# A change to a kernel

A Trainium2 kernel in Tile for eight cores. Each change is traced through the code before it is run; then its result is given, and at the end why.

## The inputs

From the reference program:

~~~python
kernel_name = 'mk_flamingo_gated_d1_seqx_r4_0e3946'
~~~

The reference program's inputs, by name, type and shape, before any split over the cores:

~~~text
x: bfloat16 [4, 512, 512]
ctx_2048: bfloat16 [4, 512, 512]
g_xattn: bfloat16 [1]
g_ffn: bfloat16 [1]
L0_ffn_gate_w: bfloat16 [16, 512]
L0_ffn_gate_b: bfloat16 [16]
L0_ffn_w1: bfloat16 [16, 352, 512]
L0_ffn_b1: bfloat16 [16, 352]
L0_ffn_w2: bfloat16 [16, 512, 352]
L0_ffn_b2: bfloat16 [16, 512]
L0_ffn_w3: bfloat16 [16, 352, 512]
L0_ffn_b3: bfloat16 [16, 352]
L0_ffn_ws1: bfloat16 [704, 512]
L0_ffn_bs1: bfloat16 [704]
L0_ffn_ws2: bfloat16 [512, 704]
L0_ffn_bs2: bfloat16 [512]
L0_ffn_ws3: bfloat16 [704, 512]
L0_ffn_bs3: bfloat16 [704]
~~~

## The kernel

This version passes the check below.

~~~python
import math
import concourse.bass as bass
from concourse import mybir
from concourse.masks import make_identity
A = mybir.AluOpType
F = mybir.ActivationFunctionType
X = mybir.AxisListType.X
BF = mybir.dt.bfloat16
F32 = mybir.dt.float32
U32 = mybir.dt.uint32
GROUPS = [list(range(8))]
CORES = ("core_a", "core_b", "hbm")
VELT = float(2**20 + 1)
SUBN = float(1.5 * 2**14)
def input_shard_spec():
    return {
        "x": (("core_a", "core_b"), "hbm", None),
        "ctx_2048": (("core_a", "core_b"), None, None),
        "L0_ffn_w1": (CORES, None, None),
        "L0_ffn_w2": (CORES, None, None),
        "L0_ffn_w3": (CORES, None, None),
        "L0_ffn_b1": (CORES, None),
        "L0_ffn_b3": (CORES, None),
    }
def body(nc, tc, ins, env):
    P, W, H, U, PS, bank = (env[n] for n in ("P", "W", "H", "U", "PS", "bank"))
    xs, cs, gt, gw, gb, b2e, br, wr, raw2 = (env[n] for n in ("xs", "cs", "gt", "gw", "gb", "b2e", "br", "wr", "raw2"))
    ident, ones16, iota16, cst, rstd, out, NT = (env[n] for n in ("ident", "ones16", "iota16", "cst", "rstd", "out", "NT"))
    def ks(k):
        return slice(128 * k, 128 * k + 128)
    x1 = P.tile([128, 2, 512], F32, name="x1")
    xT = P.tile([128, 2, 2, 4, 64], BF, name="xT")
    XT = [[P.tile([128, 8, 4, 64], BF, name="XT%d%d" % (t, i)) for i in range(2)] for t in range(2)]
    CB = [P.tile([128, 8, 2, 128], BF, name="CB%d" % t) for t in range(2)]
    gT = P.tile([128, 4, 16], BF, name="gT")
    biasT = P.tile([128, 16], F32, name="biasT")
    wq = P.tile([128, 4, 512], BF, name="wq")
    WT = P.tile([128, 8, 2, 4, 128], BF, name="WT")
    W2 = P.tile([128, 8, 512], BF, name="W2")
    tg = P.tile([128, 2], F32, name="tg")
    T = {}
    def x_stats(tt, center=True):
        s6 = W.tile([128, 6], F32, tag="s6", name="s6")
        nc.vector.bn_stats(s6[:], xs[:, tt, :])
        mv = P.tile([128, 2], F32, name="mvx%d" % tt)
        nc.vector.bn_aggr(mv[:], s6[:])
        ng = P.tile([128, 1], F32, name="ng%d" % tt)
        nc.vector.tensor_scalar(ng[:], mv[:, 0:1], -1.0, None, A.mult)
        T["rs", tt], T["ng", tt] = rstd(mv, "x%d" % tt), ng
        if center:
            x_center(tt)
    def x_center(tt):
        ng = T["ng", tt]
        xc = T["xc", tt] = P.tile([128, 512], F32, name="xc%d" % tt)
        nc.scalar.activation(xc[:], xs[:, tt, :], F.Identity, bias=ng[:, 0:1])
    def x_amax(tt):
        a4 = T["a4", tt] = P.tile([128, 4], F32, name="a4_%d" % tt)
        nc.vector.tensor_reduce(a4[:], T["xc", tt][:].rearrange("p (k d) -> p k d", d=128), X, A.max,
                                apply_absolute_value=True)
    def x_floor(tt):
        dq = T["dq", tt] = P.tile([128, 4], F32, name="dq%d" % tt)
        nc.vector.tensor_scalar(dq[:], T["a4", tt][:], T["rs", tt][:, 0:1], 1e-4, A.mult, A.max)
    def x_scales(tt):
        rs, dq = T["rs", tt], T["dq", tt]
        nc.vector.tensor_scalar(dq[:], dq[:], 1.0 / 448.0, None, A.mult)
        s4 = T["s4", tt] = P.tile([128, 4], F32, name="s4_%d" % tt)
        nc.vector.reciprocal(s4[:], dq[:])
        nc.vector.tensor_scalar(s4[:], s4[:], rs[:, 0:1], None, A.mult)
    def x_v(tt):
        v = T["vx", tt] = P.tile([128, 512], F32, name="vx%d" % tt)
        for k in range(4):
            nc.scalar.activation(v[:, ks(k)], T["xc", tt][:, ks(k)], F.Copy, scale=T["s4", tt][:, k:k + 1])
    def rnd1(v, key):
        d = T["d", key] = H.tile([128, 512], F32, tag="d", name="d")
        nc.vector.scalar_tensor_tensor(d[:], v[:], VELT, v[:], A.mult, A.subtract)
    def rnd2(v, key):
        q = T["q", key] = P.tile([128, 512], BF, name="q" + key)
        nc.vector.scalar_tensor_tensor(q[:], v[:], VELT, T["d", key][:], A.mult, A.subtract)
    def rnd3(key):
        q = T["q", key]
        nc.vector.tensor_scalar(q[:], q[:], SUBN, SUBN, A.add, A.subtract)
        return q
    def round_fp8(v, key):
        rnd1(v, key)
        rnd2(v, key)
        return rnd3(key)
    def x_deq(tt):
        q = rnd3("x%d" % tt)
        q2 = T["q2", tt] = P.tile([128, 512], BF, name="q2x%d" % tt)
        dq = T["dq", tt]
        if tt == 0:
            for k in range(4):
                nc.scalar.activation(q2[:, ks(k)], q[:, ks(k)], F.Copy, scale=dq[:, k:k + 1])
        else:
            nc.gpsimd.tensor_tensor(q2[:].rearrange("p (k d) -> p k d", d=128),
                                    q[:].rearrange("p (k d) -> p k d", d=128),
                                    dq[:].unsqueeze(2).to_broadcast([128, 4, 128]), A.mult)
    def x_turn_mm(tt):
        pt = T["xt", tt] = bank("b", BF)
        for k in range(4):
            nc.tensor.transpose(pt[:, ks(k)], T["q2", tt][:, ks(k)], ident[:])
    def x_turn_evac(tt):
        xqt = T["xq", tt] = P.tile([128, 512], BF, name="xqt%d" % tt)
        nc.scalar.activation(xqt[:], T["xt", tt][:, 0:512], F.Copy)
    def x_turn(tt):
        x_turn_mm(tt)
        x_turn_evac(tt)
    def up_weights(j, act=True, tag="a"):
        m = 64 if j == 7 else 128
        pt = bank(tag, BF)
        pv = pt[:].rearrange("p (w k h) -> p w k h", w=2, k=4)
        for w, nm in enumerate(("w1", "w3")):
            raw = wr[nm][0]
            for k in range(4):
                nc.tensor.transpose(pv[:, w, k, 0:m], raw[0:m, j, ks(k)], ident[0:m, 0:m])
        T["wt", j] = pv
        if act:
            up_evac(j)
    def up_evac(j, act=True):
        m = 64 if j == 7 else 128
        if act:
            nc.scalar.activation(WT[:, j, :, :, 0:m], T["wt", j][:, :, :, 0:m], F.Copy)
        else:
            nc.vector.tensor_copy(WT[:, j, :, :, 0:m], T["wt", j][:, :, :, 0:m])
    def down_weights(j, tag="b"):
        pt = T["w2", j] = bank(tag, BF)
        for i in range(2):
            c0 = 128 * (j + i)
            m = min(128, 960 - c0)
            for k in range(4):
                nc.tensor.transpose(pt[0:m, 512 * i + 128 * k:512 * i + 128 * k + 128],
                                    raw2[:, k, c0:c0 + m], ident[:])
    def down_evac(j):
        pt = T["w2", j]
        if j == 6:
            nc.vector.tensor_copy(W2[:, 6, :], pt[:, 0:512])
            nc.vector.tensor_copy(W2[0:64, 7, :], pt[0:64, 512:1024])
        else:
            nc.vector.tensor_copy(W2[:, j:j + 2, :].rearrange("p j d -> p (j d)"), pt[:])
    def att_mm(tt, nbs):
        pa = bank("b")
        T["pa", tt, min(nbs) // 2] = pa
        for nb in nbs:
            for k in range(4):
                nc.tensor.matmul(pa[:, ks(nb % 2)], T["xq", tt][:, ks(k)], wq[:, k, ks(nb)],
                                 start=(k == 0), stop=(k == 3), skip_group_check=True)
    def att_x1(tt, i):
        sl = slice(256 * i, 256 * i + 256)
        if i == 0:
            T["s12", tt] = P.tile([128, 2, 6], F32, name="s12_%d" % tt)
        nc.vector.scalar_tensor_tensor(x1[:, tt, sl], T["pa", tt, i][:, 0:256], tg[:, 0:1], xs[:, tt, sl], A.mult, A.add)
        nc.vector.bn_stats(T["s12", tt][:, i, :], x1[:, tt, sl])
    def ln2(tt):
        mv = T["mv2", tt] = P.tile([128, 2], F32, name="mvy%d" % tt)
        nc.vector.bn_aggr(mv[:], T["s12", tt][:].rearrange("p n s -> p (n s)"))
        if tt == 0:
            rs = T["rs2", tt] = P.tile([128, 1], F32, name="rsy0")
            nc.scalar.activation(rs[:], mv[:, 1:2], F.Ln, bias=cst[:, 0:1])
            nc.scalar.activation(rs[:], rs[:], F.Exp, scale=-0.5)
        else:
            T["rs2", tt] = rstd(mv, "y%d" % tt)
    def ln2_x(tt, i):
        if i == 0:
            T["xn", tt] = P.tile([128, 512], BF, name="xn%d" % tt)
        hf = slice(256 * i, 256 * i + 256)
        nc.vector.tensor_scalar(T["xn", tt][:, hf], x1[:, tt, hf], T["mv2", tt][:, 0:1], T["rs2", tt][:, 0:1],
                                A.subtract, A.mult)
    def ln2_turn(tt, i):
        pt = bank("b", BF)
        for k in range(2):
            nc.tensor.transpose(pt[:, ks(k)], T["xn", tt][:, ks(2 * i + k)], ident[:])
        pv = pt[:, 0:256].rearrange("p (k c n) -> p c k n", k=2, c=2)
        for c in range(2):
            o = xT[:, tt, c, 2 * i:2 * i + 2, :]
            if i == 0:
                nc.scalar.activation(o, pv[:, c, :, :], F.Copy)
            else:
                nc.vector.tensor_copy(o, pv[:, c, :, :])
    def gather(tt):
        for c in range(2):
            dst = XT[tt][c]
            with tc.collective(replica_groups=GROUPS, shared_outs=[dst[:]], sems=1, stream="ag%d%d" % (tt, c)) as cc:
                (recv,) = cc.sems
                inc = cc.remote_dma_broadcast_einops(dst[:].rearrange("p r k n -> p r (k n)"),
                                                     xT[:, tt, c, :, :].rearrange("p k n -> p (k n)"),
                                                     remote_sem=recv, repeat="R p f -> S p R f")
                cc.wait_inc(recv, inc, acquire=[dst[:]])
    def logits(tt):
        pl = T["pl", tt] = bank("b")
        for c in range(2):
            for k in range(4):
                nc.tensor.matmul(pl[64 * c:64 * c + 64, 0:16], xT[:, tt, c, k, :], gT[:, k, :],
                                 start=(k == 0), stop=(k == 3))
        nm = P.tile([128, 1], F32, name="nm%d" % tt)
        nc.vector.tensor_reduce(nm[:], pl[:, 0:16], X, A.max, negate=True)
        ex = T["ex", tt] = P.tile([128, 16], F32, name="ex%d" % tt)
        sm = T["sm", tt] = P.tile([128, 1], F32, name="sm%d" % tt)
        if tt == 0:
            nc.scalar.activation(ex[:], pl[:, 0:16], F.Exp, bias=nm[:, 0:1], accum_out=sm[:])
        else:
            lg = P.tile([128, 16], F32, name="lg%d" % tt)
            nc.vector.tensor_scalar(lg[:], pl[:, 0:16], nm[:, 0:1], None, A.add)
            nc.gpsimd.tensor_tensor(ex[:], cst[:, 2:18], lg[:], A.pow)
    def choose_a(tt):
        ex, sm = T["ex", tt], T["sm", tt]
        if tt == 1:
            nc.vector.tensor_reduce(sm[:], ex[:], X, A.add)
        rc = W.tile([128, 1], F32, tag="rc", name="rc")
        nc.vector.reciprocal(rc[:], sm[:])
        bi = W.tile([128, 16], F32, tag="bi", name="bi")
        nc.vector.scalar_tensor_tensor(bi[:], ex[:], rc[:, 0:1], gb[:], A.mult, A.add)
        m8 = W.tile([128, 8], F32, tag="m8", name="m8")
        nc.vector.max(m8[:], bi[:])
        T["m8", tt], T["bi", tt], T["rc", tt] = m8, bi, rc
    def choose_b(tt):
        ex, m8, bi, rc = T["ex", tt], T["m8", tt], T["bi", tt], T["rc", tt]
        i8 = W.tile([128, 8], U32, tag="i8", name="i8")
        nc.vector.max_index(i8[:], m8[:], bi[:])
        f8 = W.tile([128, 8], F32, tag="f8", name="f8")
        nc.vector.tensor_copy(f8[:], i8[:])
        oh = W.tile([128, 16, 6], F32, tag="oh", name="oh")
        nc.vector.tensor_tensor(oh[:], iota16[:].unsqueeze(2).to_broadcast([128, 16, 6]),
                                f8[:, 0:6].unsqueeze(1).to_broadcast([128, 16, 6]), A.is_equal)
        mk = W.tile([128, 16], F32, tag="mk", name="mk")
        nc.vector.tensor_reduce(mk[:], oh[:], X, A.add)
        cb = T["cb", tt] = P.tile([128, 17], BF, name="cb%d" % tt)
        nc.vector.memset(cb[:, 16:17], 1.0)
        nc.vector.scalar_tensor_tensor(cb[:, 0:16], ex[:], rc[:, 0:1], mk[:], A.mult, A.mult)
    def spread(tt):
        cb = T["cb", tt]
        cbr = P.tile([128, 16, 128], BF, name="cbr%d" % tt)
        for g in range(4):
            pc = bank("b")
            for e in range(4):
                nc.tensor.matmul(pc[:, ks(e)], cb[:, 4 * g + e:4 * g + e + 1].to_broadcast([128, 128]), ident[:],
                                 start=True, stop=True, skip_group_check=True)
            o = cbr[:, 4 * g:4 * g + 4, :].rearrange("p e n -> p (e n)")
            if g % 2 == 0:
                nc.scalar.activation(o, pc[:], F.Copy)
            else:
                nc.vector.tensor_copy(o, pc[:])
        with tc.collective(replica_groups=GROUPS, shared_outs=[CB[tt][:]], sems=1, stream="aa%d" % tt) as cc:
            (recv,) = cc.sems
            inc = cc.remote_dma_broadcast_einops(
                CB[tt][:].rearrange("p r e n -> p r (e n)"),
                cbr[:].rearrange("p (s e) n -> p s (e n)", e=2),
                remote_sem=recv, rearrange="R p S f -> S p R f")
            cc.wait_inc(recv, inc, acquire=[CB[tt][:]])
    def cb_turn(tt):
        pct = bank("b", BF)
        nc.tensor.transpose(pct[0:17, 0:128], T["cb", tt][:], ident[:])
        ct = T["ct", tt] = P.tile([17, 128], BF, name="ct%d" % tt)
        nc.vector.tensor_copy(ct[:], pct[0:17, 0:128])
    x_stats(0)
    am = P.tile([128, 16], BF, name="am")
    def c_amax(i):
        nc.vector.tensor_reduce(am[:, 8 * i:8 * i + 8],
                                cs[:, 2 * i:2 * i + 2, :].rearrange("p n (k d) -> p (n k) d", d=128),
                                X, A.max, apply_absolute_value=True)
    c_amax(0)
    x_amax(0)
    x_floor(0)
    c_amax(1)
    pcs = []
    for nb in range(3):
        pt = bank("b", BF)
        for k in range(4):
            nc.tensor.transpose(pt[:, ks(k)], cs[:, nb, ks(k)], ident[:])
        pcs.append(pt)
    up_weights(0)
    up_weights(1)
    pam = bank("a", BF)
    nc.tensor.transpose(pam[0:16, 0:128], am[:], ident[:])
    x_scales(0)
    mx16 = P.tile([16, 1], F32, name="mx16")
    nc.vector.tensor_reduce(mx16[:], pam[0:16, 0:128], X, A.max)
    dg = P.tile([16, 16], BF, name="dg")
    nc.vector.tensor_scalar(dg[:], ident[0:16, 0:16], mx16[:, 0:1], None, A.mult)
    pbm = bank("a")
    nc.tensor.matmul(pbm[:, 0:16], ones16[:], dg[:], start=True, stop=True)
    nc.scalar.activation(tg[:], gt[:], F.Exp, scale=2.0)
    x_v(0)
    dqw = P.tile([128, 16], F32, name="dqw")
    nc.vector.tensor_scalar(dqw[:], pbm[:, 0:16], 1e-6, 1.0 / 448.0, A.max, A.mult)
    sqw = P.tile([128, 16], F32, name="sqw")
    nc.vector.reciprocal(sqw[:], dqw[:])
    sqk = P.tile([128, 4], F32, name="sqk")
    nc.vector.tensor_scalar(sqk[:], sqw[:, 12:16], VELT, None, A.mult)
    c3 = cs[:, 3, :].rearrange("p (k d) -> p k d", d=128)
    pv = P.tile([128, 4, 128], F32, name="pv")
    pk = P.tile([128, 4, 128], F32, name="pk")
    pq = P.tile([128, 4, 128], BF, name="pq")
    nc.gpsimd.tensor_tensor(pv[:], c3, sqw[:, 12:16].unsqueeze(2).to_broadcast([128, 4, 128]), A.mult)
    nc.gpsimd.tensor_tensor(pk[:], c3, sqk[:].unsqueeze(2).to_broadcast([128, 4, 128]), A.mult)
    nc.gpsimd.tensor_tensor(pv[:], pk[:], pv[:], A.subtract)
    nc.gpsimd.tensor_tensor(pq[:], pk[:], pv[:], A.subtract)
    vc = {}
    def c_v(nb):
        vc[nb] = P.tile([128, 512], F32, name="vc%d" % nb)
        for k in range(4):
            nc.scalar.activation(vc[nb][:, ks(k)], pcs[nb][:, ks(k)], F.Copy,
                                 scale=sqw[:, 4 * nb + k:4 * nb + k + 1])
    def c_deq(nb, src, act):
        for k in range(4):
            sc = dqw[:, 4 * nb + k:4 * nb + k + 1]
            if act:
                nc.scalar.activation(wq[:, k, ks(nb)], src[:, ks(k)], F.Copy, scale=sc)
            else:
                nc.vector.tensor_scalar(wq[:, k, ks(nb)], src[:, ks(k)], sc, None, A.mult)
    c_v(0)
    c_v(1)
    c_v(2)
    rnd1(T["vx", 0], "x0")
    nc.vector.tensor_scalar(tg[:], tg[:], 1.0, None, A.add)
    nc.vector.reciprocal(tg[:], tg[:])
    nc.vector.tensor_scalar(tg[:], tg[:], -2.0, 1.0, A.mult, A.add)
    rnd2(T["vx", 0], "x0")
    x_deq(0)
    up_weights(2, None)
    x_turn_mm(0)
    up_weights(3, None)
    rnd1(vc[0], "c0")
    rnd1(vc[1], "c1")
    rnd2(vc[0], "c0")
    rnd2(vc[1], "c1")
    rnd3("c0")
    c_deq(0, T["q", "c0"], True)
    nc.vector.tensor_scalar(pq[:], pq[:], SUBN, SUBN, A.add, A.subtract)
    pt3 = bank("b", BF)
    for k in range(4):
        nc.tensor.transpose(pt3[:, ks(k)], pq[:, k, :], ident[:])
    rnd1(vc[2], "c2")
    rnd3("c1")
    nc.gpsimd.tensor_tensor(wq[:, :, ks(1)], T["q", "c1"][:].rearrange("p (k d) -> p k d", d=128),
                            dqw[:, 4:8].unsqueeze(2).to_broadcast([128, 4, 128]), A.mult)
    x_turn_evac(0)
    c_deq(3, pt3, True)
    rnd2(vc[2], "c2")
    rnd3("c2")
    c_deq(2, T["q", "c2"], False)
    pg = bank("b", BF)
    for k in range(4):
        nc.tensor.transpose(pg[:, 16 * k:16 * k + 16], gw[:, ks(k)], ident[0:16, 0:16])
    up_evac(2)
    att_mm(0, (0, 1))
    att_x1(0, 0)
    att_mm(0, (3, 2))
    att_x1(0, 1)
    up_evac(3)
    up_weights(4, None)
    up_weights(5, None)
    ln2(0)
    up_evac(4)
    nc.vector.tensor_copy(gT[:].rearrange("p k e -> p (k e)"), pg[:, 0:64])
    x_stats(1, False)
    down_weights(0, "a")
    down_weights(2, "a")
    down_weights(4, "b")
    ln2_x(0, 0)
    ln2_x(0, 1)
    ln2_turn(0, 0)
    ln2_turn(0, 1)
    gather(0)
    up_evac(5)
    logits(0)
    nc.scalar.preload_act_table_set("silu_and_others")
    pbt = bank("a", BF)
    nc.tensor.transpose(pbt[:, 0:16], br[:], ident[0:16, 0:16])
    down_evac(0)
    choose_a(0)
    down_evac(2)
    choose_b(0)
    nc.vector.tensor_copy(biasT[:], pbt[:, 0:16])
    up_weights(6, None, "b")
    down_weights(6, "b")
    down_evac(4)
    x_center(1)
    hl = P.tile([128, 2, 256], BF, name="hl")
    def loc(p, m):
        return p[0:m, 0:256].rearrange("p (t c n) -> p t c n", t=2, c=2)
    def local_up(j):
        m = 64 if j == 7 else 128
        p1, p3 = bank("a"), bank("a")
        for k in range(4):
            nc.tensor.matmul(loc(p1, m), WT[:, j, 0, k, 0:m], xT[:, :, :, k, :], start=(k == 0), stop=(k == 3))
        for k in range(4):
            nc.tensor.matmul(loc(p3, m), WT[:, j, 1, k, 0:m], xT[:, :, :, k, :], start=(k == 0), stop=(k == 3))
        s = H.tile([128, 512], BF, tag="s", name="s")
        nc.scalar.activation(s[0:m, 0:256], p1[0:m, 0:256], F.Silu, bias=biasT[0:m, j:j + 1])
        nc.vector.scalar_tensor_tensor(hl[0:m, j - 6, :], p3[0:m, 0:256], biasT[0:m, 8 + j:9 + j],
                                       s[0:m, 0:256], A.add, A.mult)
    def local_down(tt):
        pz = bank("b")
        sl = ks(tt)
        nc.tensor.matmul(pz[:], T["ct", tt][:], b2e[:], start=True, stop=False)
        nc.tensor.matmul(pz[:], hl[:, 0, sl], W2[:, 6, :], start=False, stop=False)
        nc.tensor.matmul(pz[:], hl[0:64, 1, sl], W2[0:64, 7, :], start=False, stop=True)
        nc.vector.scalar_tensor_tensor(x1[:, tt, :], pz[:], tg[:, 1:2], x1[:, tt, :], A.mult, A.add)
    og = P.tile([128, 2, 8, 512], BF, name="og")
    fo = P.tile([128, 2, 512], BF, name="fo")
    blocks = [(0, 0, 64), (0, 64, 64), (1, 0, 64), (1, 64, 48), (1, 112, 16)]
    last = len(blocks) - 1
    def r3(ap, nt):
        return ap.rearrange("p (r t) -> p r t", t=nt)
    def up(blk, j):
        tt, off, nt = blocks[blk]
        n = 8 * nt
        p1, p3 = bank("a"), bank("a")
        for k in range(4):
            nc.tensor.matmul(r3(p1[:, 0:n], nt), WT[:, j, 0, k, :], XT[tt][off // 64][:, :, k, off % 64:off % 64 + nt],
                             start=(k == 0), stop=(k == 3))
        for k in range(4):
            nc.tensor.matmul(r3(p3[:, 0:n], nt), WT[:, j, 1, k, :], XT[tt][off // 64][:, :, k, off % 64:off % 64 + nt],
                             start=(k == 0), stop=(k == 3))
        s = H.tile([128, 512], BF, tag="s", name="s")
        nc.scalar.activation(s[:, 0:n], p1[:, 0:n], F.Silu, bias=biasT[:, j:j + 1])
        u = U.tile([128, 512], BF, tag="u", name="u")
        nc.vector.scalar_tensor_tensor(u[:, 0:n], p3[:, 0:n], biasT[:, 8 + j:9 + j], s[:, 0:n], A.add, A.mult)
        return u
    def weigh(blk, j, u):
        tt, off, nt = blocks[blk]
        n = 8 * nt
        h = W.tile([128, 512], BF, tag="h%d" % j, name="h%d" % j)
        if j in (0, 1):
            parts = ((0, 128, 0),)
        elif j == 2:
            parts = ((0, 96, 0), (96, 128, 1))
        elif j in (3, 4):
            parts = ((0, 128, 1),)
        else:
            parts = ((0, 64, 1), (64, 128, None))
        for a, b, e in parts:
            if e is None:
                nc.vector.tensor_copy(h[a:b, 0:n], u[a:b, 0:n])
            else:
                nc.vector.tensor_tensor(r3(h[a:b, 0:n], nt), r3(u[a:b, 0:n], nt),
                                        CB[tt][a:b, :, e, off:off + nt], A.mult)
        return h
    def down(blk, hs):
        tt, off, nt = blocks[blk]
        n = 8 * nt
        ya = [bank("b") for _ in range(4)]
        for j in range(NT):
            for k in range(4):
                nc.tensor.matmul(ya[k][:, 0:n], W2[:, j, ks(k)], hs[j][:, 0:n],
                                 start=(j == 0), stop=(j == NT - 1))
        yb = (W.tile([128, 8, 4, nt], BF, tag="yb", name="yb") if nt == 64
              else P.tile([128, 8, 4, nt], BF, name="yb%d" % blk))
        for k in range(4):
            if k % 2 == 0:
                nc.scalar.activation(yb[:, :, k, :], r3(ya[k][:, 0:n], nt), F.Copy)
            else:
                nc.vector.tensor_copy(yb[:, :, k, :], r3(ya[k][:, 0:n], nt))
        rs = T["rs", "y", blk] = P.tile([128, 4, nt], BF, name="rs%d" % blk)
        with tc.collective(replica_groups=GROUPS, shared_outs=[rs[:]], shared_ins=[yb[:]], sems=1,
                           stream="rs%d" % (blk % 2)) as cc:
            (recv,) = cc.sems
            inc = cc.remote_dma_broadcast_einops(
                rs[:].rearrange("p k t -> p (k t)"), yb[:].rearrange("p s k t -> p s (k t)"),
                remote_sem=recv, reduce="R p S f -> S p f", op=A.add)
            cc.wait_inc(recv, inc, acquire=[rs[:]], acquire_for_writing=[yb[:]])
    x1b = P.tile([16, 512], F32, name="x1b")
    def finish(blk):
        tt, off, nt = blocks[blk]
        rs = T["rs", "y", blk]
        pt = bank("a", BF)
        p0 = 0 if blk == last else off
        rows = slice(p0, p0 + nt)
        if blk == last:
            f = P.tile([16, 512], BF, name="fl")
            o = P.tile([16, 8, 512], BF, name="ol")
            fv, ov, xv = f[:], o[:], x1b[:]
        else:
            fv, ov, xv = fo[rows, tt, :], og[rows, tt, :, :], x1[rows, tt, :]
        for k in range(4):
            nc.tensor.transpose(pt[rows, ks(k)], rs[:, k, :], ident[:])
        nc.vector.scalar_tensor_tensor(fv, pt[rows, 0:512], tg[rows, 1:2], xv, A.mult, A.add)
        with tc.collective(replica_groups=GROUPS, shared_outs=[ov], sems=1, stream="og%d" % (blk % 2)) as cc:
            (recv,) = cc.sems
            inc = cc.remote_dma_broadcast_einops(ov, fv, remote_sem=recv, repeat="R p f -> S p R f")
            cc.wait_inc(recv, inc, acquire=[ov])
        nc.sync.dma_start(out=out[128 * tt + off:128 * tt + off + nt, :, :], in_=ov)
    def attention1():
        for i in range(2):
            pa = T["pa", 1, i] = bank("b")
            for k in range(4):
                nc.tensor.matmul(pa[:, 0:256], T["xq", 1][:, ks(k)], wq[:, k, 256 * i:256 * i + 256],
                                 start=(k == 0), stop=(k == 3))
        att_x1(1, 0)
        att_x1(1, 1)
    def normed1():
        ln2_x(1, 0)
        ln2_x(1, 1)
    def turned1():
        ln2_turn(1, 0)
        ln2_turn(1, 1)
        gather(1)
    def rounded1():
        rnd1(T["vx", 1], "x1")
        rnd2(T["vx", 1], "x1")
    def finish_weights():
        up_evac(6, False)
        up_weights(7, None, "b")
    fill = {
        (0, 0): lambda: (finish_weights(), down_evac(6)), (0, 1): lambda: (spread(0), x_amax(1), x_floor(1), cb_turn(0)),
        (0, 2): lambda: (x_scales(1), up_evac(7, False)), (0, 3): lambda: x_v(1),
        (0, 4): rounded1, (0, 5): lambda: x_deq(1),
        (1, 0): lambda: x_turn(1), (1, 1): attention1, (1, 2): lambda: ln2(1), (1, 3): normed1, (1, 4): turned1,
        (1, 5): lambda: logits(1),
        (2, 0): lambda: choose_a(1), (2, 1): lambda: choose_b(1), (2, 2): lambda: spread(1),
        (2, 3): lambda: cb_turn(1), (2, 4): lambda: local_up(6), (2, 5): lambda: local_up(7),
        (3, 0): lambda: (local_down(0), local_down(1), nc.sync.dma_start(out=x1b[:], in_=x1[112:128, 1, :])),
        (3, 1): lambda: finish(0), (3, 2): lambda: finish(1), (3, 5): lambda: finish(2),
    }
    for blk in range(len(blocks)):
        us, hs = [], []
        lag = {0: 4, 2: 5}.get(blk, 1)
        for j in range(NT):
            us.append(up(blk, j))
            if j >= lag:
                hs.append(weigh(blk, j - lag, us[j - lag]))
            if (blk, j) in fill:
                fill[blk, j]()
        for j in range(NT - lag, NT):
            hs.append(weigh(blk, j, us[j]))
        down(blk, hs)
    finish(3)
    finish(4)
def kernel(tc, ins, outs):
    nc = tc.nc
    x, ctx = ins["x"], ins["ctx_2048"]
    out = outs[0][:, :, :].flatten().rearrange("(r s d) -> s r d", r=8, d=512)
    NT = 6
    with tc.sbuf_pool(name="big", bufs=1) as P, tc.sbuf_pool(name="work", bufs=2) as W, \
            tc.sbuf_pool(name="hbuf", bufs=3) as H, tc.sbuf_pool(name="ubuf", bufs=8) as U, tc.psum_pool(name="ps", bufs=4) as PS:
        def bank(tag, dt=F32):
            return PS.tile([128, 512 if dt == F32 else 1024], dt, tag=tag, name=tag)
        nc.scalar.preload_act_table_set("natural_log_exp_and_others")
        xs = P.tile([128, 2, 512], BF, name="xs")
        xr = x[:, :, :].flatten().rearrange("(t p d) -> p t d", p=128, d=512)
        cs = P.tile([128, 4, 512], BF, name="cs")
        cr = ctx[:, :, :].flatten().rearrange("(n p d) -> p n d", p=128, d=512)
        nc.sync.dma_start(out=xs[:, 0, :], in_=xr[:, 0, :])
        for i in range(2):
            nc.sync.dma_start(out=cs[:, 2 * i:2 * i + 2, :], in_=cr[:, 2 * i:2 * i + 2, :])
        wr = {}
        for nm, sh in (("w1", "ws1"), ("w3", "ws3")):
            raw = P.tile([128, 8, 512], BF, name="raw" + nm)
            flat = ins["L0_ffn_" + nm][:, :, :].flatten().rearrange("(h d) -> h d", d=512)
            wr[nm] = (raw, flat, ins["L0_ffn_" + sh])
        def load_up(a, b):
            for nm in ("w1", "w3"):
                raw, flat, shd = wr[nm]
                nc.sync.dma_start(out=raw[:, a:b, :],
                                  in_=flat[128 * a:128 * b, :].rearrange("(j p) d -> p j d", p=128))
        load_up(0, 1)
        load_up(1, 2)
        gt = P.tile([128, 2], BF, name="gt")
        nc.sync.dma_start(out=gt[:, 0:1], in_=ins["g_xattn"][:].partition_broadcast(128))
        nc.sync.dma_start(out=gt[:, 1:2], in_=ins["g_ffn"][:].partition_broadcast(128))
        gw = P.tile([16, 512], BF, name="gw")
        nc.sync.dma_start(out=gw[:], in_=ins["L0_ffn_gate_w"][:, :])
        gb = P.tile([128, 16], BF, name="gb")
        nc.sync.dma_start(out=gb[:], in_=ins["L0_ffn_gate_b"][:].partition_broadcast(128))
        nc.sync.dma_start(out=xs[:, 1, :], in_=xr[:, 1, :])
        load_up(2, 5)
        pid = nc.sync.partition_id()
        for nm in ("w1", "w3"):
            raw, flat, shd = wr[nm]
            nc.sync.dma_start(out=raw[0:64, 5, :], in_=flat[640:704, :])
            nc.sync.dma_start(out=raw[64:128, 5, :], in_=shd[bass.ds(pid * 64, 64), :])
        br = P.tile([16, 128], BF, name="br")
        nc.gpsimd.memset(br[:], 0.0)
        for i, (nm, sh) in enumerate((("b1", "bs1"), ("b3", "bs3"))):
            bfl = ins["L0_ffn_" + nm][:, :].flatten()
            bsh = ins["L0_ffn_" + sh]
            nc.sync.dma_start(out=br[8 * i:8 * i + 5, :], in_=bfl[0:640].rearrange("(j p) -> j p", p=128))
            nc.sync.dma_start(out=br[8 * i + 5:8 * i + 6, 0:64], in_=bfl[640:704].unsqueeze(0))
            nc.sync.dma_start(out=br[8 * i + 5:8 * i + 6, 64:128], in_=bsh[bass.ds(pid * 64, 64)].unsqueeze(0))
            nc.sync.dma_start(out=br[8 * i + 6:8 * i + 7, :], in_=bsh[512:640].unsqueeze(0))
            nc.sync.dma_start(out=br[8 * i + 7:8 * i + 8, 0:64], in_=bsh[640:704].unsqueeze(0))
        raw2 = P.tile([128, 4, 960], BF, name="raw2")
        w2, ws2 = ins["L0_ffn_w2"], ins["L0_ffn_ws2"]
        for e in range(2):
            nc.sync.dma_start(out=raw2[:, :, 352 * e:352 * e + 352],
                              in_=w2[e, :, :].rearrange("(k p) h -> p k h", p=128))
        w2v = ws2[:, :].rearrange("(k p) h -> p k h", p=128)
        nc.sync.dma_start(out=raw2[:, :, 704:768], in_=w2v[:, :, bass.ds(pid * 64, 64)])
        for nm in ("w1", "w3"):
            raw, flat, shd = wr[nm]
            nc.sync.dma_start(out=raw[:, 6, :], in_=shd[512:640, :])
            nc.sync.dma_start(out=raw[0:64, 7, :], in_=shd[640:704, :])
        nc.sync.dma_start(out=raw2[:, :, 768:960], in_=w2v[:, :, 512:704])
        b2e = P.tile([17, 512], BF, name="b2e")
        nc.sync.dma_start(out=b2e[0:16, :], in_=ins["L0_ffn_b2"][:, :])
        nc.sync.dma_start(out=b2e[16:17, :], in_=ins["L0_ffn_bs2"][:].unsqueeze(0))
        ident = P.tile([128, 128], BF, name="ident")
        make_identity(nc, ident[:])
        ones16 = P.tile([16, 128], BF, name="ones16")
        nc.vector.memset(ones16[:], 1.0)
        iota16 = P.tile([128, 16], F32, name="iota16")
        nc.gpsimd.iota(iota16[:], pattern=[[1, 16]], base=0, channel_multiplier=0,
                       allow_small_or_imprecise_dtypes=True)
        cst = P.tile([128, 18], F32, name="cst")
        nc.gpsimd.memset(cst[:, 0:1], 1e-5)
        nc.gpsimd.memset(cst[:, 1:2], -0.5)
        nc.gpsimd.memset(cst[:, 2:18], math.e)
        def rstd(mv, key):
            rs = P.tile([128, 1], F32, name="rs" + key)
            nc.vector.tensor_scalar(rs[:], mv[:, 1:2], 1e-5, None, A.add)
            nc.gpsimd.tensor_tensor(rs[:], rs[:], cst[:, 1:2], A.pow)
            return rs
        xq = {}
        order = tc.manual_schedule(engines={mybir.EngineType.PE, mybir.EngineType.Activation, mybir.EngineType.DVE})
        with order:
            body(nc, tc, ins, locals())
~~~

## The check

Each version is built for the chip and then run in the instruction-level simulator with its race detector on. The run must end, and the outputs must be finite and agree with the reference within bounds. A version can fail by a data race, a semaphore race, a deadlock, NaN or inf, wrong values, a read of memory that it has not written, or a refusal by the build. The simulator fills memory that was never written with NaN and refuses most reads of bytes that still belong to an earlier tile. Tile gives a tile its slot at its first write; tiles of one tag take their slots in the order in which the code first writes them, while other ready work may be reordered; a deadlock over slots is found when the kernel is built. The race detector takes semaphore waits and drains, with what follows from them, as order. Queue order serves between TensorE's matmuls and transposes, except in the row-tile case below; on another engine it does not order a compute instruction's write after an earlier compute instruction's read, whatever the distance. It also counts as data races, when nothing orders them, two engines on one PSUM bank and 32-partition quadrant, reads included; two matmuls from different row tiles of one tiling mode into one bank and quadrant; and two Pool instructions in which different Q7 cores both read or both write the same 16 partitions, the cores being counted from each operand's start partition. A wait on an engine's compute instruction covers its earlier compute instructions. Most reads of SBUF or PSUM bytes last written under another tensor's name are refused, padding included.

## Change 1, to the kernel above

~~~diff
--- before.py
+++ after.py
@@ -24,24 +24,27 @@
     }
 def body(nc, tc, ins, env):
     P, W, H, U, PS, bank = (env[n] for n in ("P", "W", "H", "U", "PS", "bank"))
-    xs, cs, gt, gw, gb, b2e, br, wr, raw2 = (env[n] for n in ("xs", "cs", "gt", "gw", "gb", "b2e", "br", "wr", "raw2"))
+    xs, cs, gt, gw, gb, br, wr, raw2 = (env[n] for n in ("xs", "cs", "gt", "gw", "gb", "br", "wr", "raw2"))
+    W2, D, pid = (env[n] for n in ("W2", "D", "pid"))
     ident, ones16, iota16, cst, rstd, out, NT = (env[n] for n in ("ident", "ones16", "iota16", "cst", "rstd", "out", "NT"))
     def ks(k):
         return slice(128 * k, 128 * k + 128)
     x1 = P.tile([128, 2, 512], F32, name="x1")
     xT = P.tile([128, 2, 2, 4, 64], BF, name="xT")
     XT = [[P.tile([128, 8, 4, 64], BF, name="XT%d%d" % (t, i)) for i in range(2)] for t in range(2)]
-    CB = [P.tile([128, 8, 2, 128], BF, name="CB%d" % t) for t in range(2)]
+    CB = [P.tile([128, 2, 8, 128], BF, name="CB%d" % t) for t in range(2)]
+    hl = P.tile([128, 2, 256], BF, name="hl")
     gT = P.tile([128, 4, 16], BF, name="gT")
     biasT = P.tile([128, 16], F32, name="biasT")
     wq = P.tile([128, 4, 512], BF, name="wq")
     WT = P.tile([128, 8, 2, 4, 128], BF, name="WT")
-    W2 = P.tile([128, 8, 512], BF, name="W2")
     tg = P.tile([128, 2], F32, name="tg")
     T = {}
+    def x_bn(tt):
+        s6 = T["s6", tt] = P.tile([128, 6], F32, name="s6_%d" % tt)
+        nc.vector.bn_stats(s6[:], xs[:, tt, :])
     def x_stats(tt, center=True):
-        s6 = W.tile([128, 6], F32, tag="s6", name="s6")
-        nc.vector.bn_stats(s6[:], xs[:, tt, :])
+        s6 = T["s6", tt]
         mv = P.tile([128, 2], F32, name="mvx%d" % tt)
         nc.vector.bn_aggr(mv[:], s6[:])
         ng = P.tile([128, 1], F32, name="ng%d" % tt)
@@ -227,30 +230,21 @@
         nc.vector.memset(cb[:, 16:17], 1.0)
         nc.vector.scalar_tensor_tensor(cb[:, 0:16], ex[:], rc[:, 0:1], mk[:], A.mult, A.mult)
     def spread(tt):
-        cb = T["cb", tt]
-        cbr = P.tile([128, 16, 128], BF, name="cbr%d" % tt)
-        for g in range(4):
-            pc = bank("b")
-            for e in range(4):
-                nc.tensor.matmul(pc[:, ks(e)], cb[:, 4 * g + e:4 * g + e + 1].to_broadcast([128, 128]), ident[:],
-                                 start=True, stop=True, skip_group_check=True)
-            o = cbr[:, 4 * g:4 * g + 4, :].rearrange("p e n -> p (e n)")
-            if g % 2 == 0:
-                nc.scalar.activation(o, pc[:], F.Copy)
-            else:
-                nc.vector.tensor_copy(o, pc[:])
-        with tc.collective(replica_groups=GROUPS, shared_outs=[CB[tt][:]], sems=1, stream="aa%d" % tt) as cc:
+        pct = bank("b", BF)
+        nc.tensor.transpose(pct[64:81, 0:128], T["cb", tt][:], ident[:])
+        ct = hl[64:81, 1, ks(tt)]
+        nc.vector.tensor_copy(ct, pct[64:81, 0:128])
+        call = P.tile([128, 8, 128], BF, name="call%d" % tt)
+        with tc.collective(replica_groups=GROUPS, shared_outs=[call[64:80, :, :]], sems=1, stream="aa%d" % tt) as cc:
             (recv,) = cc.sems
-            inc = cc.remote_dma_broadcast_einops(
-                CB[tt][:].rearrange("p r e n -> p r (e n)"),
-                cbr[:].rearrange("p (s e) n -> p s (e n)", e=2),
-                remote_sem=recv, rearrange="R p S f -> S p R f")
-            cc.wait_inc(recv, inc, acquire=[CB[tt][:]])
-    def cb_turn(tt):
-        pct = bank("b", BF)
-        nc.tensor.transpose(pct[0:17, 0:128], T["cb", tt][:], ident[:])
-        ct = T["ct", tt] = P.tile([17, 128], BF, name="ct%d" % tt)
-        nc.vector.tensor_copy(ct[:], pct[0:17, 0:128])
+            inc = cc.remote_dma_broadcast_einops(call[64:80, :, :], hl[64:80, 1, ks(tt)],
+                                                 remote_sem=recv, repeat="R p f -> S p R f")
+            cc.wait_inc(recv, inc, acquire=[call[64:80, :, :]])
+        cd = D.tile([16, 1024], BF, name="cd%d" % tt)
+        nc.sync.dma_start(out=cd[:, :], in_=call[64:80, :, :].rearrange("p r n -> p (r n)"))
+        nc.sync.dma_start(out=CB[tt][:].rearrange("p e r n -> p (e r n)"),
+                          in_=cd[:, :].flatten()[bass.ds(pid * 2048, 2048)].partition_broadcast(128))
+    x_bn(0)
     x_stats(0)
     am = P.tile([128, 16], BF, name="am")
     def c_amax(i):
@@ -352,7 +346,7 @@
     ln2(0)
     up_evac(4)
     nc.vector.tensor_copy(gT[:].rearrange("p k e -> p (k e)"), pg[:, 0:64])
-    x_stats(1, False)
+    x_bn(1)
     down_weights(0, "a")
     down_weights(2, "a")
     down_weights(4, "b")
@@ -366,16 +360,17 @@
     nc.scalar.preload_act_table_set("silu_and_others")
     pbt = bank("a", BF)
     nc.tensor.transpose(pbt[:, 0:16], br[:], ident[0:16, 0:16])
+    x_stats(1, False)
+    choose_a(0)
     down_evac(0)
-    choose_a(0)
-    down_evac(2)
     choose_b(0)
     nc.vector.tensor_copy(biasT[:], pbt[:, 0:16])
+    down_evac(2)
     up_weights(6, None, "b")
     down_weights(6, "b")
-    down_evac(4)
+    up_weights(7, None, "b")
+    spread(0)
     x_center(1)
-    hl = P.tile([128, 2, 256], BF, name="hl")
     def loc(p, m):
         return p[0:m, 0:256].rearrange("p (t c n) -> p t c n", t=2, c=2)
     def local_up(j):
@@ -392,9 +387,8 @@
     def local_down(tt):
         pz = bank("b")
         sl = ks(tt)
-        nc.tensor.matmul(pz[:], T["ct", tt][:], b2e[:], start=True, stop=False)
-        nc.tensor.matmul(pz[:], hl[:, 0, sl], W2[:, 6, :], start=False, stop=False)
-        nc.tensor.matmul(pz[:], hl[0:64, 1, sl], W2[0:64, 7, :], start=False, stop=True)
+        nc.tensor.matmul(pz[:], hl[:, 0, sl], W2[:, 6, :], start=True, stop=False)
+        nc.tensor.matmul(pz[:], hl[0:81, 1, sl], W2[0:81, 7, :], start=False, stop=True)
         nc.vector.scalar_tensor_tensor(x1[:, tt, :], pz[:], tg[:, 1:2], x1[:, tt, :], A.mult, A.add)
     og = P.tile([128, 2, 8, 512], BF, name="og")
     fo = P.tile([128, 2, 512], BF, name="fo")
@@ -434,7 +428,7 @@
                 nc.vector.tensor_copy(h[a:b, 0:n], u[a:b, 0:n])
             else:
                 nc.vector.tensor_tensor(r3(h[a:b, 0:n], nt), r3(u[a:b, 0:n], nt),
-                                        CB[tt][a:b, :, e, off:off + nt], A.mult)
+                                        CB[tt][a:b, e, :, off:off + nt], A.mult)
         return h
     def down(blk, hs):
         tt, off, nt = blocks[blk]
@@ -498,23 +492,18 @@
     def rounded1():
         rnd1(T["vx", 1], "x1")
         rnd2(T["vx", 1], "x1")
-    def finish_weights():
-        up_evac(6, False)
-        up_weights(7, None, "b")
     fill = {
-        (0, 0): lambda: (finish_weights(), down_evac(6)), (0, 1): lambda: (spread(0), x_amax(1), x_floor(1), cb_turn(0)),
-        (0, 2): lambda: (x_scales(1), up_evac(7, False)), (0, 3): lambda: x_v(1),
-        (0, 4): rounded1, (0, 5): lambda: x_deq(1),
-        (1, 0): lambda: x_turn(1), (1, 1): attention1, (1, 2): lambda: ln2(1), (1, 3): normed1, (1, 4): turned1,
-        (1, 5): lambda: logits(1),
-        (2, 0): lambda: choose_a(1), (2, 1): lambda: choose_b(1), (2, 2): lambda: spread(1),
-        (2, 3): lambda: cb_turn(1), (2, 4): lambda: local_up(6), (2, 5): lambda: local_up(7),
+        (0, 0): lambda: (down_evac(4), x_amax(1), x_floor(1)), (0, 1): lambda: (up_evac(6, False), x_scales(1)),
+        (0, 2): lambda: (x_v(1), down_evac(6), up_evac(7, False)),
+        (0, 3): rounded1, (0, 4): lambda: x_deq(1), (0, 5): lambda: x_turn(1),
+        (1, 0): attention1, (1, 1): lambda: ln2(1), (1, 2): normed1, (1, 3): turned1, (1, 4): lambda: logits(1),
+        (2, 0): lambda: spread(1), (2, 2): lambda: local_up(6), (2, 3): lambda: local_up(7),
         (3, 0): lambda: (local_down(0), local_down(1), nc.sync.dma_start(out=x1b[:], in_=x1[112:128, 1, :])),
         (3, 1): lambda: finish(0), (3, 2): lambda: finish(1), (3, 5): lambda: finish(2),
     }
     for blk in range(len(blocks)):
         us, hs = [], []
-        lag = {0: 4, 2: 5}.get(blk, 1)
+        lag = {0: 5, 2: 5}.get(blk, 1)
         for j in range(NT):
             us.append(up(blk, j))
             if j >= lag:
@@ -523,6 +512,9 @@
                 fill[blk, j]()
         for j in range(NT - lag, NT):
             hs.append(weigh(blk, j, us[j]))
+        if blk == 1:
+            choose_a(1)
+            choose_b(1)
         down(blk, hs)
     finish(3)
     finish(4)
@@ -532,7 +524,8 @@
     out = outs[0][:, :, :].flatten().rearrange("(r s d) -> s r d", r=8, d=512)
     NT = 6
     with tc.sbuf_pool(name="big", bufs=1) as P, tc.sbuf_pool(name="work", bufs=2) as W, \
-            tc.sbuf_pool(name="hbuf", bufs=3) as H, tc.sbuf_pool(name="ubuf", bufs=8) as U, tc.psum_pool(name="ps", bufs=4) as PS:
+            tc.sbuf_pool(name="hbuf", bufs=3) as H, tc.sbuf_pool(name="ubuf", bufs=8) as U, tc.psum_pool(name="ps", bufs=4) as PS, \
+            tc.tile_pool(name="dram", bufs=1, space=bass.MemoryType.DRAM) as D:
         def bank(tag, dt=F32):
             return PS.tile([128, 512 if dt == F32 else 1024], dt, tag=tag, name=tag)
         nc.scalar.preload_act_table_set("natural_log_exp_and_others")
@@ -591,9 +584,9 @@
             nc.sync.dma_start(out=raw[:, 6, :], in_=shd[512:640, :])
             nc.sync.dma_start(out=raw[0:64, 7, :], in_=shd[640:704, :])
         nc.sync.dma_start(out=raw2[:, :, 768:960], in_=w2v[:, :, 512:704])
-        b2e = P.tile([17, 512], BF, name="b2e")
-        nc.sync.dma_start(out=b2e[0:16, :], in_=ins["L0_ffn_b2"][:, :])
-        nc.sync.dma_start(out=b2e[16:17, :], in_=ins["L0_ffn_bs2"][:].unsqueeze(0))
+        W2 = P.tile([128, 8, 512], BF, name="W2")
+        nc.sync.dma_start(out=W2[64:80, 7, :], in_=ins["L0_ffn_b2"][:, :])
+        nc.sync.dma_start(out=W2[80:81, 7, :], in_=ins["L0_ffn_bs2"][:].unsqueeze(0))
         ident = P.tile([128, 128], BF, name="ident")
         make_identity(nc, ident[:])
         ones16 = P.tile([16, 128], BF, name="ones16")
~~~

### Trace

1. The diff, hunk by hunk.
- `body` header: `b2e` leaves, and `W2`, `D`, `pid` come from `env`. `CB` becomes [128, 2, 8, 128], `hl` is created early, and `W2` moves to `kernel`.
- `x_bn` splits off `bn_stats`; `s6` moves from tag "s6" in `W` to two tiles in `P`.
- `spread` now holds one "b" bank (`pct`), a copy into `hl[64:81, 1, ...]`, a broadcast into `call[64:80]`, a DRAM tile `cd`, and a broadcast load at `pid * 2048`. `cb_turn` goes.
- Before the loop: `x_bn(1)` early, `x_stats(1, False)` later. `down_evac(4)` leaves; `up_weights(7, None, "b")` and `spread(0)` enter.
- `local_down`: two matmuls, the second with K = 81.
- `weigh`: index order of `CB`.
- `fill`: evacuations and the x chain shift; `choose_a(1)`, `choose_b(1)` move to the end of block 1; `lag` of block 0 is 5.
- Pools: a DRAM pool. `b2` and `bs2` load into `W2[64:81, 7, :]`.

2. Names. `env` is `locals()` of `kernel` at the call, where `W2`, `D` and `pid` are already bound. `b2e` is read nowhere any more. `cb_turn` is called nowhere. Closed.

3. Does the `CB` layout still give expert e of core s? `call` partition 64 + i holds gate row i, free (r, n). `cd` is [16, 1024], so flat offset `pid * 2048` covers rows 2·pid and 2·pid + 1, each of 8·128 elements. For pid = 7 the range is 14336 to 16384, exactly the end. The view `"p e r n -> p (e r n)"` matches, and `CB[tt][a:b, e, :, off:off + nt]` is [.., 8, nt], as `r3` wants. The old send gave experts (s e), so core s had 2s and 2s+1. This agrees if `partition_id` is the rank in `GROUPS`, a list of 0 to 7.

4. Is the DRAM round trip ordered? The Trainium skill's DMA page says two DMAs on one queue are not ordered and that the completion semaphore must be awaited. `cd` is a tile of a pool, so the read after the write is a tracked dependency and a wait is generated. Closed.

5. `local_down`. Rows 0 to 63 of `hl[:, 1, :]` come from `local_up(7)` with m = 64, and rows 64 to 80 from `spread(0)` and `spread(1)`. `W2[0:64, 7, :]` comes from `down_evac(6)`, `W2[64:80, 7, :]` from `b2`, and `W2[80:81, 7, :]` from `bs2`. Column 16 of `cb` is `memset` to 1.0 and lands in row 80, which meets `bs2`. The first matmul has `start=True` and the last `stop=True`. All 81 rows have a writer. Closed.

6. Operand legality in `spread`. The output `pct[64:81, 0:128]` is BF, as is `cb`, and starts at partition 64, a legal column tile. 17 partitions fit in 64 to 95. The copy reads and writes at partition 64. Closed.

7. The x chain. `x_stats(1, False)` reads `T["s6", 1]`, written by `x_bn(1)` earlier. `x_center(1)` after `spread(0)` reads `ng1`, written by then. In the fill, `x_amax(1)` at (0, 0), `x_scales(1)` at (0, 1), `x_v(1)` at (0, 2), rounding at (0, 3), `x_deq(1)` at (0, 4) and `x_turn(1)` at (0, 5) keep the order. Closed.

8. PSUM slots. `tc.psum_pool(name="ps", bufs=4)` gives tags "a" and "b" four slots each; a tile is 2 KiB, one bank, and the eight banks are full. The "b" tiles up to `logits(0)`, in code order: three `pcs`, `xt`, `pt3`, `pg`, two `pa`, then `down_weights(4, "b")`, two of `ln2_turn(0, ...)`, and `pl`. The `pcs` are read by `c_v`, `xt` by `x_turn_evac(0)`, `pt3` by `c_deq(3, ...)`, the `pa` by `att_x1`, `pg` by the `gT` copy, the `ln2_turn` pair by their own copies, `pl` by `nm` and `ex`. All those reads are before the changed region. The one "b" tile still unread is that of `T["w2", 4]`.

9. What reads `T["w2", 4]`? Only `down_evac(4)`, on the Vector engine. Before the change it stood right after `down_weights(6, "b")`. Now it is `(0, 0): lambda: (down_evac(4), x_amax(1), x_floor(1))`, after `up(0, 0)`.

10. The "b" tiles first written in the new stretch, counted by hand.
- `T["w2", 4]`: live, 1.
- `up_weights(6, None, "b")`: `act` is None, so no evacuation; reader `up_evac(6, False)` at (0, 1). Live, 2.
- `down_weights(6, "b")`: reader `down_evac(6)` at (0, 2). Live, 3.
- `up_weights(7, None, "b")`: reader `up_evac(7, False)` at (0, 2). Live, 4.
- `spread(0)`: `pct = bank("b", BF)`: a fifth tile for four slots.

11. Can any of the four be released before `pct` is written? The transpose into `pct` needs one of `down_evac(4)`, `up_evac(6, False)`, `down_evac(6)`, `up_evac(7, False)` done. All four are Vector work (`nc.vector.tensor_copy`). `tc.manual_schedule` names PE, Activation and DVE, so the Vector engine keeps the written order. In that order `nc.vector.tensor_copy(ct, pct[64:81, 0:128])` stands before all four. That copy waits for the transpose, the transpose waits for a slot, and the slot waits for a Vector instruction behind the copy.

12. Could another route break the cycle? Tag "a" cannot lend slots to "b". `down_evac(4)` is also behind `up(0, 0)`, whose matmuls stand behind the `pct` transpose on TensorE. The old order had `down_evac(4)` before the loop, then `up_evac(6, False)` before `up_weights(7, None, "b")` and `down_evac(6)` before `spread(0)`, so the old `spread` began with only the `up_weights(7)` tile unread. No route remains; the cycle stands on every schedule that keeps the written order.

13. Remaining places. `U` has 8 buffers against at most six live `u` tiles under `lag` 5. At the end of block 1 `choose_a(1)` reads `ex1`, made by `logits(1)` at (1, 4). `spread(1)` at (2, 0) takes one "b" bank after `down(1, hs)` has its reads in order. None of these adds a fault.

14. Weighing. Data layout, operand coverage and ordering close. The only finding is the slot cycle at `pct` in `spread(0)`: five live "b" tiles for four slots, with every release queued behind the copy that needs the fifth. It needs no particular timing and is met when slots are assigned at build. The forecast is a deadlock found by the build.

Verdict before the run: it deadlocks (chance of passing: 4 in 100).

### Result

The version deadlocked.

~~~text
concourse.bass_interp.DeadlockException: Deadlock detected!
Tile b_542 (needed by I-543, InstMatmult from kernel.py::234) is waiting for a slot of tag 'b' (without tag= or offset=, a tile's tag is its name) of pool 'ps' (bufs=4); all of that tag's slots are held by b_438, b_515, b_524, b_533.
If the tiles on a line above must be live at the same time, raise bufs= for their tag or give some of them another tag.
Core 0, ins I-544, InstTensorCopy from kernel.py::236 deadlocked waiting for instruction I-543, InstMatmult from kernel.py::234 to complete in instruction I-544
Core 0, ins I-549, InstRemoteDMABroadcastHostgenTriggerAnt from kernel.py::240 deadlocked waiting for instruction I-544, InstTensorCopy from kernel.py::236 to complete in instruction I-549
Core 0, ins I-550, InstRemoteWaitInc from kernel.py::242 deadlocked waiting for instruction I-549, InstRemoteDMABroadcastHostgenTriggerAnt from kernel.py::240 to complete in instruction I-550
Core 0, ins I-552, InstDMACopy from kernel.py::244 deadlocked waiting for instruction I-550, InstRemoteWaitInc from kernel.py::242 to complete in instruction I-552
Core 0, ins I-553, InstDMACopy from kernel.py::245 deadlocked waiting for instruction I-552, InstDMACopy from kernel.py::244 to complete in instruction I-553
Core 0, ins I-561, InstMatmult from kernel.py::404 deadlocked waiting for instruction I-543, InstMatmult from kernel.py::234 to start in instruction I-561
Core 0, ins I-562, InstMatmult from kernel.py::404 deadlocked waiting for instruction I-561, InstMatmult from kernel.py::404 to start in instruction I-562
Core 0, ins I-563, InstMatmult from kernel.py::404 deadlocked waiting for instruction I-562, InstMatmult from kernel.py::404 to start in instruction I-563
Core 0, ins I-565, InstMatmult from kernel.py::407 deadlocked wait
~~~

## Trying a fix

Steps 10 and 11 found this fault. I-543 (line 234) is `spread(0)`'s transpose, and I-544 (line 236) its copy; b_438, b_515, b_524 and b_533 fill tag 'b'. Step 12 names the old order. A repair must let `pct` be written and read before `up_weights(7, None, "b")`.

~~~diff
--- before.py
+++ after.py
@@ -369,6 +369,6 @@
     up_weights(6, None, "b")
     down_weights(6, "b")
+    spread(0)
     up_weights(7, None, "b")
-    spread(0)
     x_center(1)
     def loc(p, m):
~~~

`pct` is now the fourth live "b" tile after those of `down_weights(4)`, `up_weights(6)` and `down_weights(6)`. Its copy waits only for work already queued, and frees the slot for `up_weights(7)`. The next "b" tile comes at (0, 5), after all four evacuations. The risk that remains is a fault the deadlock hid, in the DRAM round trip, the 17-row transpose at partition 64 or the K = 81 matmul; none shows by reading. Chance of passing: 86 in 100.

The patched version passed the check.

The run confirms that the cycle at `pct` is gone and that no second fault was hidden behind it; the patched version was not run on a chip. The patch cures the fault. It gives up the overlap of `up_weights(7, None, "b")` with the wait for `cb`. "A repair must let `pct` be written and read before" it is too strong: `down_evac(4)` moved ahead of `spread(0)` would also free a slot.

## Why change 1 failed

The rule, which the message states, is that a tile whose tag has all its slots held waits for a release. At least one release must therefore not depend on that tile; a release that stands behind the tile's own reader on an engine kept in written order does depend on it. Before the change, `down_evac(4)`, `up_evac(6, False)` and `down_evac(6)` stood ahead of `spread(0)` and kept slots free for it.

On a chip. The build stops while the instructions are being ordered, so no program exists and nothing reaches a chip.

The trace in hindsight. The forecast was right, by the true cause. Steps 10 and 11 decided it, and they hold. Step 11 took the written order from the name `tc.manual_schedule`, whose body is not printed; the message supports it for TensorE, where I-561 waits for I-543 to start, and the cycle fits it for the Vector engine. Step 3 left open whether `partition_id` is the rank; the deadlock does not settle that, but the patched version keeps the line and agrees with the reference.

To carry over. When a change moves PSUM evacuations later or tile writes earlier in a manually scheduled kernel, count the unread tiles of the tag at each new first write, and check that, where no slot is free, some release does not depend on that tile. Where that engine is kept in written order, a release on the engine of that tile's own reader counts as such only if it stands ahead of that reader.
